# A change to a kernel

A Trainium2 kernel in raw Bass. Each change is traced through the code before it is run; then its result is given, and at the end why.

## The inputs

The reference program's inputs, by name, type and shape:

~~~text
L0_attn_x: float32 [2, 1024, 128]
L0_attn_w_down_q: float32 [64, 128]
L0_attn_w_down_kv: float32 [64, 128]
L0_attn_w_up_q: float32 [1024, 64]
L0_attn_w_up_k: float32 [1024, 64]
L0_attn_w_up_v: float32 [1024, 64]
L0_attn_w_out: float32 [128, 1024]
L0_attn_ln_scale: float32 [128]
L0_attn_ln_bias: float32 [128]
L0_ffn_gate_w: float32 [128, 8]
L0_ffn_gate_b: float32 [8]
L0_ffn_w1: float32 [8, 128, 512]
L0_ffn_b1: float32 [8, 512]
L0_ffn_w2: float32 [8, 512, 128]
L0_ffn_b2: float32 [8, 128]
L0_c: float32 [2, 128]
L0_wmod: float32 [128, 768]
~~~

## The kernel

This version passes the check below. Parts that the changes do not touch are left out, as marked.

~~~python
from contextlib import ExitStack
import numpy as np
import concourse.bass as bass
from concourse import mybir
ALU = mybir.AluOpType
ACT = mybir.ActivationFunctionType
AX = mybir.AxisListType
F32 = mybir.dt.float32
F32R = mybir.dt.float32r
I32 = mybir.dt.int32
P = 128
B, S, D = 2, 1024, 128
# ... lines 13 to 21 left out
E, F = 8, 512
NSL = TB + E - 1
GS = 3
NY = 16
NR = 4
NI = 10
NG = B * NSL // GS
NA = NG // B
FOLD = H // 2 * D + F // P + D
WROW = F + F // P + D
PAD = 4
ROW = D + PAD + D
# ... lines 34 to 36 left out
def ge(eng, sem, value):
    if value > 0:
        eng.wait_ge(sem, value)
def build(nc, t, out):
    ctx = ExitStack()
    with ctx:
# ... lines 43 to 48 left out
        h0_row = sb("h0", [P, NT, ROW])
        h0 = h0_row[:, :, 0:D]
        x_sb = h0_row[:, :, D + PAD:ROW]
# ... lines 52 to 63 left out
        mod = sb("mod", [P, B, 6, D])
# ... lines 65 to 80 left out
        w2_all = big[:, 0:F * E].rearrange("p (e n) -> p e n", e=E)
# ... lines 82 to 101 left out
        xs_row = sb("xs_row", [P, 2, GS, ROW])
# ... lines 103 to 106 left out
        xs_dram = [nc.dram_tensor(f"xs_dram{b}", [NSL * P, ROW], F32, kind="Internal").ap() for b in range(B)]
# ... lines 108 to 120 left out
        ring += [p_flat[:, n * WROW:(n + 1) * WROW] for n in range(NI - 6)]
        w1_sb = [r[:, 0:F] for r in ring]
        b1_sb = [r[:, F:F + F // P] for r in ring]
        b2_sb = [r[:, F + F // P:WROW] for r in ring]
        ys = [c_all[:].rearrange("p t d -> p (t d)")[:, n * D:(n + 1) * D] for n in range(8)]
        ys += [p_flat[:, (NI - 6) * WROW + n * D:(NI - 6) * WROW + (n + 1) * D] for n in range(NY - 8)]
        xT = [moe[:, n, :] for n in range(2)]
        xs = [xs_row[:, n, :, :] for n in range(2)]
        xs += [hT[:, n * GS * ROW:(n + 1) * GS * ROW].rearrange("p (t d) -> p t d", d=ROW) for n in range(2)]
# ... lines 130 to 133 left out
        zero = sb("zero", [P, D + PAD])
        tri = sb("tri", [P, P])
        ones_sq = sb("ones_sq", [P, P])
# ... lines 137 to 153 left out
        signals = {
            "cond_exp": "exp(-c) is there (scalar)",
            "cond_wide": "silu(c) as equal columns (vector)",
            "mod_product": "a part of the modulations is in PSUM (tensor)",
            "mod_copied": "and in SBUF (scalar)",
            "mod_scales": "1 is added to the scales (vector)",
            "gates": "the gates are kept away from zero (vector)",
            "residual": "a batch's x has its gated first block input (gpsimd)",
            "g_product": "half of the folded output weights is in PSUM (tensor)",
            "g_copied": "and in SBUF (scalar)",
            "g_gated": "one batch's, times its gate (gpsimd)",
            "var_ready": "variances of a batch's tokens, before the attention (vector)",
            "dev_ready": "their roots (scalar)",
            "inv_ready": "the inverse roots of batch 1's and its shifts (vector)",
# ... lines 168 to 171 left out
            "tile_norm_1": "the same for batch 1 (scalar)",
            "features_T": "four tiles transposed (tensor)",
            "features": "and scaled and biased in SBUF (scalar)",
            "latent_product": "a part of the latents (tensor)",
            "latent_hi": "its upper bits (scalar)",
            "latent_lo": "its lower bits (batch 0: vector, batch 1: gpsimd)",
            "latent_copied": "batch 1: the whole of it is in SBUF (scalar)",
            "value_product": "a batch's latents with tokens on partitions (tensor)",
            "values": "and in SBUF (scalar)",
# ... lines 181 to 184 left out
            "weights_split": "a step of the split of a pair's up projections (gpsimd)",
            "up_product": "a part of q or k and its swapped twin are in PSUM (tensor)",
            "turned": "a product with cos or sin (vector)",
            "swapped": "its halves of 32 rows changed places, in SBUF (scalar)",
            "rotated": "their sum: a part of the rotated q or k, in PSUM (vector)",
            "upper": "its upper bits (scalar)",
            "lower": "its lower bits; its banks are free (vector)",
            "up_copied": "pair 1: a part and its twin are in SBUF (scalar)",
            "pool_turned": "pair 1: a product with cos or sin (gpsimd)",
            "pool_rotated": "pair 1: their sum (gpsimd)",
            "pool_upper": "pair 1: its upper bits (scalar)",
            "pool_lower": "pair 1: its lower bits (gpsimd)",
            "max_product": "both heads' scores of 128 queries for the maxima (tensor)",
            "max_reduced": "their rows' maxima (vector)",
            "max_row": "both heads' maxima of half the queries, negated (vector)",
            "scores": "both heads' scores of a step, less the maximum (tensor)",
            "probs": "their probabilities (scalar)",
            "sums": "values times a step's probabilities, both heads (tensor)",
            "added": "a step is in the sums of probabilities (gpsimd)",
            "den_product": "a pair's denominators; half of the last pair's (tensor)",
            "den_read": "and read (scalar)",
            "den_columns": "half of the last pair's, queries on partitions (tensor)",
            "inverses": "denominators inverted (vector)",
            "sums_copied": "latent sums of half a pair are in SBUF (scalar)",
            "divided": "and divided (vector)",
            "out_product": "half a pair's share of the output (tensor)",
            "out_added": "and added to x (vector)",
            "var2_ready": "variances of batch 0's sums, then of batch 1's by halves (vector)",
            "inv2_step": "a step of batch 0's inverse roots (gpsimd)",
            "inv2_ready": "the inverse roots, batch 0's with their shifts (gpsimd)",
            "norm2_rows": "batch 0's sums normalised (scalar)",
            "norm2_scaled": "and scaled (gpsimd)",
            "norm2": "second block input: batch 0's (gpsimd), then batch 1's by halves (vector)",
            "norm2_T": "half of it transposed (tensor)",
            "norm2_features": "and in SBUF (scalar)",
            "logit_product": "a batch's logits (tensor)",
            "logits": "biased, less their maximum (vector)",
            "logit_exp": "their exponentials (scalar)",
            "counts": "running counts of the experts' tokens (vector)",
            "counts_before": "summed over partitions (tensor)",
            "weighted": "a batch's tokens times their score (vector)",
            "slots": "first a batch's slots, then its tiles' experts (vector)",
            "slots_T": "a tile of slots transposed (tensor)",
            "slots_in": "and in SBUF (scalar)",
            "hidden_product": "a tile's hidden layer (tensor)",
# ... lines 230 to 236 stand in the diff
        c_in, wmod_in, lns_in, down_in, rot_in, vo_in, gatew_in = [
            sem(n) for n in ("c_in", "wmod_in", "lns_in", "down_in", "rot_in", "vo_in", "gatew_in")]
        x_in = [sem(f"x_in{b}") for b in range(B)]
        up_in = sem("up_in")
        row_placed = [sem(f"row_placed{n}") for n in range(2)]
        den_cols_in, inv_out, inv_in = sem("den_cols_in"), sem("inv_out"), sem("inv_in")
        mod_col_in = sem("mod_col_in")
        zeros_out, scattered = sem("zeros_out"), sem("scattered")
        group_in = [sem(f"group_in{n}") for n in range(NR)]
        weights_in = sem("weights_in")
        expert_in = [sem(f"expert_in{n}") for n in range(NI)]
        tile_in = sem("tile_in")
        placed = [sem(f"placed{n}") for n in range(NY)]
        block = ctx.enter_context(nc.Block())
        LAST = NPAIR - 1
        def n_step(p, st):
            return NSTEP * p + st + 1
        def n_add(p, st):
            half, kt = divmod(st, TB)
            return 2 * (TB - 1) * p + (TB - 1) * half + max(kt, 1)
        def wait_adds(eng, p, st):
            eng.wait_ge(s["added"], n_add(p, st))
        def n_part(p, half):
            return 2 * p + half + 1
        def n_den(p, half=0):
            return p + 1 + (half if p == LAST else 0)
        def buf(p, half):
            return 2 if half else p % 2
        def quarter(j):
            return slice(32 * j, 32 * j + 32)
        def n_unit(q, u):
            return 4 * (q == 1) + u + 1 if q < 2 else 4 * (q - 1) + u + 1
        def n_up(q, u):
            return n_unit(q, u) + (4 if q >= 2 else 0)
        def uppers(q, n):
            return (s["pool_upper"], n - 4) if q == 1 else (s["upper"], n)
        def lowers(q):
            return (s["pool_lower"], 4) if q == 1 else (s["lower"], all_units(q))
        def all_units(q):
            return n_unit(q, 3)
        def n_swap(q, u):
            return 4 * (q - 2) + u + 1
        def unit_columns(q, u):
            w, half = UNITS[u]
            return w, slice(half * HALF, (half + 1) * HALF)
        def units_of_max(q, n):
            qt, kh = max_tile(n)
            return n_unit(q, max(UNITS.index((0, qt // 4)), UNITS.index((1, kh))))
        def max_tile(n):
# ... lines 286 to 292 stand in the diff
        V_BANK = [ps_m[:, 0, :], ps_m[:, 0, :]]
        U_BANKS = [(ps_s[:, 0, :], ps_s[:, 1, :]), (ps_s[:, 2, :], ps_s[:, 3, :]), (ps_m[:, 0, :], ps_m[:, 1, :]), (ps_o[:], ps_x[:])]
        def unit_banks(q, u):
            return U_BANKS[u] if q < 2 else (ps_x[:], tmp)
        last_banks = [(ps_m[:, 0, :], ps_x[:]), (ps_x[:], ps_m[:, 1, :])]
        Y_BANK = [ps_s[:, 3, :], ps_o[:], ps_x[:]]
        logit_bank = [ps_x[:], ps_m[:, 0, :]]
        count_bank = [ps_x[:], ps_m[:, 1, :]]
        def max_banks(q, n):
            return ps_s[:, 2 * (n % 2):2 * (n % 2) + 2, :] if q == 0 else ps_m[:]
        @block.tensor
        def _(pe):
            pe.wait_ge(s["cond_wide"], 1)
            pe.wait_ge(wmod_in, 16)
            for b in range(B):
                for n in range(2):
                    nc.tensor.matmul(ps_s[:, 2 * b + n, 0:3 * D], c_rep[:, b, :], wmod_sb[:, n * 3 * D:(n + 1) * 3 * D],
                                     start=True, stop=True).then_inc(s["mod_product"], 1)
            def folded():
                pe.wait_ge(vo_in, 32)
                for n, bank in enumerate((ps_m[:, 1, :], ps_o[:])):
                    for j in range(4):
                        for h in range(2):
                            head = 2 * (4 * n + j) + h
                            ins = nc.tensor.matmul(bank[64 * h:64 * h + 64, j * P:(j + 1) * P], wuv_sb[:, head, :],
                                                   wo_sb[:, head, :], start=True, stop=True)
# ... lines 319 to 358 left out
            def maxima(q, n):
# ... lines 360 to 363 left out
                ge(pe, s["max_reduced"], n - 1 if q == 0 else NMAX * q + n)
# ... lines 365 to 369 left out
            def score(p, st):
# ... lines 371 to 373 left out
                ge(pe, s["probs"], n_step(p, st) - 2)
# ... lines 375 to 393 left out
            def pv(p, st):
                half, kt = divmod(st, TB)
                pe.wait_ge(s["probs"], n_step(p, st))
                if kt == 0:
                    ge(pe, s["sums_copied"], 2 * p + half)
# ... lines 399 to 417 left out
            def den_columns(half):
                pe.wait_ge(s["den_read"], n_den(LAST, half))
                ge(pe, s["out_added"], n_part(LAST, 0) if half else 0)
# ... lines 421 to 435 left out
            def outputs(p, half, bank):
# ... lines 437 to 475 left out
            def h2_features(b, g):
                pe.wait_ge(s["norm2"], g + 2 if b else 1)
                bank = ps_m[:, g, :] if b else ps_x[:]
                if b == 0:
                    pe.wait_ge(*lowers(LAST))
                    ge(pe, s["norm2_features"], g)
# ... lines 482 to 493 left out
            def counts_before(b):
# ... lines 495 to 497 left out
                nc.tensor.matmul(count_bank[b][:, E:2 * E], ones_sq[:], last_tile, start=True, stop=True).then_inc(s["counts_before"], 1)
            for p in range(NPAIR):
                for g in range(NGRP):
# ... lines 501 to 523 left out
                    if p == LAST:
# ... lines 525 to 530 left out
                        if g == 5:
                            outputs(p - 1, 0, ps_s[:, 3, :])
                            outputs(p - 1, 1, ps_x[:])
# ... lines 534 to 536 left out
                    elif p > 0:
# ... lines 538 to 541 left out
                        if g == 4:
                            outputs(p - 1, 0, ps_s[:, 3, :])
                        if g == 6:
                            outputs(p - 1, 1, ps_s[:, 3, :])
            pe.wait_ge(s["probs"], NSTEP * NPAIR)
            den_steps(NSTEP - 2)
            pv(LAST, NSTEP - 2)
            pv(LAST, NSTEP - 1)
            den_columns(1)
            def slots_T(i, k):
                g = k // GS
                if k == NA * GS:
                    pe.wait_ge(tile_in, 16)
                elif k % GS == 0 or k == NA * GS + 1:
                    pe.wait_ge(group_in[g % NR], 16 * (g // NR + 1))
                ge(pe, s["slots_in"], k)
                nc.tensor.transpose(ps_s[:, 2, 0:P], xs[g % NR][:, k % GS, 0:D], ident[:]).then_inc(s["slots_T"], 1)
            expert = {}
            def up_e(i, k):
                if k % (NA * GS) == 0:
                    pe.wait_ge(s["slots"], 2 * (k // (NA * GS)) + 2)
                    pe.wait_ge(weights_in, 16 * E)
                expert[k] = pe.value_load(eid[0:1, k:k + 1], min_val=0, max_val=E - 1)
                pe.wait_ge(s["slots_in"], k + 1)
                pe.wait_ge(expert_in[i], 16 * (k // NI + 1))
                ge(pe, s["hidden"], k - 1)
                for c in range(4):
                    ins = nc.tensor.matmul(ps_s[:, i % 2, c * P:(c + 1) * P], w1_sb[i][:, c * P:(c + 1) * P], xT[i % 2],
                                           start=True, stop=True)
                ins.then_inc(s["hidden_product"], 1)
            def down_e(i, k):
                pe.wait_ge(s["hidden"], k + 1)
                ge(pe, s["y_copied"], k - 2)
# ... lines 575 to 583 stand in the diff
            for k in range(NG * GS):
                up_e(k % NI, k)
                if k == T_LOG[1]:
                    logits(1, (1,))
                if k + 1 < NG * GS and k + 1 != NA * GS:
                    slots_T((k + 1) % NI, k + 1)
                if k and k != NA * GS:
                    down_e((k - 1) % NI, k - 1)
                if k == NA * GS - 1:
                    down_e(k % NI, k)
                    slots_T((k + 1) % NI, k + 1)
                if k in T_FEAT:
                    h2_features(1, T_FEAT.index(k))
                if k == T_LOG[0]:
                    logits(1, (0,))
                if k == T_CN:
                    counts_before(1)
            down_e((NG * GS - 1) % NI, NG * GS - 1)
        @block.scalar
        def _(act):
            act.wait_ge(c_in, 16)
            nc.scalar.activation(c_e[:, 0, :], c_col[:], ACT.Exp, scale=-1.0).then_inc(s["cond_exp"], 1)
            def root(n):
                act.wait_ge(s["var_ready"], n)
                ts = slice(0, TB) if n <= 2 else slice(TB, NT)
                nc.scalar.activation(sd[:, 1, ts], sd[:, 0, ts], ACT.Sqrt).then_inc(s["dev_ready"], 1)
            root(1)
            for n in range(4):
                act.wait_ge(s["mod_product"], n + 1)
                dst = mod[:, n // 2, 3 * (n % 2):3 * (n % 2) + 3, :].rearrange("p a d -> p (a d)")
                nc.scalar.copy(dst, ps_s[:, n, 0:3 * D]).then_inc(s["mod_copied"], 1)
# ... lines 615 to 623 left out
            def folded_out():
                for n, bank in enumerate((ps_m[:, 1, :], ps_o[:])):
                    act.wait_ge(s["g_product"], n + 1)
                    nc.scalar.copy(g_raw[:, n * HALF:(n + 1) * HALF], bank).then_inc(s["g_copied"], 1)
# ... lines 628 to 633 left out
            def latent_upper(n):
# ... lines 635 to 637 left out
                nc.scalar.copy((cq, ck)[w][:, c:c + HALF], C_BANK[n]).then_inc(s["latent_hi"], 1)
                if n >= 4:
                    nc.scalar.copy(latent_raw[n - 4], C_BANK[n][64:128, :]).then_inc(s["latent_copied"], 1)
            def values_out(b):
                act.wait_ge(s["value_product"], b + 1)
                nc.scalar.copy(c_all[:, TB * b:TB * b + TB, :].rearrange("p a l -> p (a l)"), V_BANK[b]).then_inc(s["values"], 1)
            def upper(q, u):
# ... lines 645 to 648 left out
                nc.scalar.copy(hi_of[w][:, q % 3, c], unit_banks(q, u)[0]).then_inc(s["upper"], 1)
            def swap(q, u):
                act.wait_ge(s["up_product"], n_up(q, u))
                act.wait_ge(s["rotated"], n_unit(q, u) - 1)
                for j in range(4):
                    ins = nc.scalar.copy(tmp[quarter(j), :], ps_x[quarter(j ^ 1), :])
# ... lines 655 to 664 left out
            def o_out(p, half):
                act.wait_ge(s["sums"], NSTEP * p + TB * half + TB)
                ge(act, s["out_product"], n_part(p, half) - (2 if half else 4))
                nc.scalar.copy(ou[:, buf(p, half), :], ps_o[:]).then_inc(s["sums_copied"], 1)
            def den_out(p, bank, half=0):
                act.wait_ge(s["den_product"], n_den(p, half))
                ge(act, den_cols_in, 64 * p)
                ge(act, s["den_columns"], half)
                nc.scalar.copy(den[:], bank).then_inc(s["den_read"], 1)
# ... lines 674 to 677 left out
            def up_copy(u):
                act.wait_ge(s["up_product"], n_unit(1, u))
                straight, swapped = unit_banks(1, u)
                nc.scalar.copy(turn_a[u], straight)
                nc.scalar.copy(turn_b[u], swapped).then_inc(s["up_copied"], 1)
            def upper_1(u):
                w, c = unit_columns(1, u)
                act.wait_ge(s["pool_rotated"], u + 1)
                nc.scalar.copy(hi_of[w][:, 1, c], turn_a[u]).then_inc(s["pool_upper"], 1)
# ... lines 687 to 709 left out
            def h2_rows(tiles):
                act.wait_ge(s["inv2_ready"], 1)
                for k in tiles:
# ... lines 713 to 715 left out
            def h2T_out(b, g):
# ... lines 717 to 721 left out
                else:
                    ins = nc.scalar.copy(to, ps_m[:, g, :] if b else ps_x[:])
# ... lines 724 to 738 left out
                    expo(p, 2 * g + 1)
                    if g % 2 and p + 2 <= LAST:
                        swap(p + 2, g // 2)
                    if g == 0 and p > 0:
                        o_out(p - 1, 1)
                    if g == 4:
                        o_out(p, 0)
                    if p == HP + 2 and g in (3, 4, 5, 6):
                        h2_rows(range(2 * g - 6, 2 * g - 4))
                    if p == LAST - 1 and g in (2, 3):
                        h2T_out(0, g - 2)
                    if p == LAST and g == 0:
                        exp_logits(0)
            den_out(LAST, ps_m[:, 1, :], 1)
            o_out(LAST, 1)
            def hidden(i, k):
                act.wait_ge(s["hidden_product"], k + 1)
                ge(act, s["y_product"], k - 1)
                for c in range(4):
                    ins = nc.scalar.activation(hid[i % 2][:, c * P:(c + 1) * P], ps_s[:, i % 2, c * P:(c + 1) * P], ACT.Relu,
                                               bias=b1_sb[i][:, c:c + 1])
                ins.then_inc(s["hidden"], 1)
            def slots_out(i, k):
                act.wait_ge(s["slots_T"], k + 1)
                ge(act, s["hidden_product"], k - 1)
                nc.scalar.copy(xT[i % 2], ps_s[:, 2, 0:P]).then_inc(s["slots_in"], 1)
            def y_out(i, k):
                act.wait_ge(s["y_product"], k + 1)
                nc.scalar.copy(ys[k % NY], Y_BANK[k % 3][:, 0:D]).then_inc(s["y_copied"], 1)
            slots_out(0, 0)
            for k in range(NA * GS):
                if k + 1 < NA * GS:
                    slots_out((k + 1) % NI, k + 1)
                hidden(k % NI, k)
                if 0 < k <= T_DVE:
                    y_out((k - 1) % NI, k - 1)
                if k in T_FEAT:
                    h2T_out(1, T_FEAT.index(k))
                if k == T_LOG[1]:
                    exp_logits(1)
            for k in range(NA * GS, NG * GS):
                slots_out(k % NI, k)
                if k > NA * GS:
                    hidden((k - 1) % NI, k - 1)
            hidden((NG * GS - 1) % NI, NG * GS - 1)
        @block.gpsimd
        def _(pool):
            V = nc.gpsimd
            V.memset(ident[:], 0.0).then_inc(s["pool_step"], 1)
            pool.wait_ge(s["pool_step"], 1)
            V.affine_select(out=ident[:], in_=ident[:], compare_op=ALU.not_equal, fill=1.0, base=0,
                            pattern=[[-1, P]], channel_multiplier=1).then_inc(s["tables"], 1)
            V.memset(ones_sq[:], 1.0)
            V.memset(half_neg[:], -0.5)
            V.memset(again[:], 1.0).then_inc(s["pool_step"], 1)
            V.memset(zero[:, 0:D], 0.0)
            V.memset(zero[:, D:D + PAD].bitcast(I32), 1 << 20).then_inc(s["pool_step"], 1)
            V.iota(h0_row[:, :, D:D + PAD].bitcast(I32), [[P, NT], [0, PAD]], base=0, channel_multiplier=1)
            pool.wait_ge(s["pool_step"], 3)
            V.memset(again[:].rearrange("p (e t) -> p e t", e=E)[:, :, 0:1], 0.0)
            V.affine_select(out=tri[:], in_=ones_sq[:], compare_op=ALU.is_gt, fill=0.0, base=0,
# ... lines 800 to 804 left out
            def split(q):
# ... lines 806 to 808 left out
                tiles = lambda a: a.rearrange("p w a c -> p (w a) c")
                hi, lo, whole = tiles(wh[:, q % 2, :, :, :]), tiles(wl[:, q % 2, :, :, :]), tiles(wu[:])
                if q >= 2:
                    hi, lo, whole = wh[:, q % 2, :, 0, :], wl[:, q % 2, :, 0, :], wu[:, :, 0, :]
                one = ones_sq[:].unsqueeze(1).to_broadcast([P, 4 if q < 2 else 2, P])
                V.tensor_tensor(hi, whole, one, ALU.mult).then_inc(s["weights_split"], 1)
# ... lines 815 to 818 left out
            def wide(b, m):
                return mod[:, b, m:m + 1, :].to_broadcast([P, TB, D])
            def gated(b):
                pool.wait_ge(s["g_copied"], 2)
                pool.wait_ge(s["value_product"], b + 1)
                V.tensor_tensor(g_all[:, b, :, :], g_raw.rearrange("p (j d) -> p j d", d=D),
                                mod[:, b, 2:3, :].to_broadcast([P, HP, D]), ALU.mult).then_inc(s["g_gated"], 1)
            def residual(b, step):
                tb = slice(b * TB, (b + 1) * TB)
                if step == 0:
                    pool.wait_ge(s["tile_norm_1" if b else "tile_norm"], TB)
                    V.tensor_tensor(h0[:, tb, :], h0[:, tb, :], wide(b, 2), ALU.mult).then_inc(s["residual"], 1)
                else:
                    pool.wait_ge(s["residual"], 2 * b + 1)
                    V.tensor_tensor(x_sb[:, tb, :], x_sb[:, tb, :], h0[:, tb, :], ALU.add).then_inc(s["residual"], 1)
            def modulate(step):
# ... lines 835 to 840 left out
                V.tensor_tensor(hb, hb, wide(1, 1 - step), (ALU.mult, ALU.add)[step]).then_inc(s["modulated"], 1)
# ... lines 842 to 851 left out
            def turn_1(u):
# ... lines 853 to 857 left out
                V.tensor_tensor(a, a, cos_sb[:, c], ALU.mult).then_inc(s["pool_turned"], 1)
                V.tensor_tensor(b, b, sin_sb[:, c], ALU.mult).then_inc(s["pool_turned"], 1)
                pool.wait_ge(s["pool_turned"], 2 * u + 2)
                V.tensor_tensor(a, a, b, ALU.add).then_inc(s["pool_rotated"], 1)
# ... lines 862 to 874 left out
            def add(p, st):
                half, kt = divmod(st, TB)
                pool.wait_ge(s["probs"], n_step(p, st))
                if kt == 1:
                    first = probs[:, (st - 1) % 4, :, :]
                    ge(pool, s["den_product"], n_den(p + half - 2))
                else:
                    first = acc[:, buf(p, half), :, :]
                    pool.wait_ge(s["added"], n_add(p, st) - 1)
                V.tensor_tensor(acc[:, buf(p, half), :, :], first, probs[:, st % 4, :, :], ALU.add).then_inc(s["added"], 1)
            def inverse_root_0():
# ... lines 886 to 892 left out
                V.tensor_tensor(shift[:], mv[:, 0:TB, 0], v, ALU.mult).then_inc(step, 1)
                pool.wait_ge(step, 3)
                V.tensor_tensor(shift[:], zero[:, 0:TB], shift[:], ALU.subtract).then_inc(s["inv2_ready"], 1)
            def modulate_2(step):
# ... lines 897 to 901 left out
                V.tensor_tensor(hb, hb, wide(0, 4 - step), (ALU.mult, ALU.add)[step]).then_inc(s[("norm2_scaled", "norm2")[step]], 1)
# ... lines 903 to 905 left out
                V.tensor_tensor(v, v, half_neg[:, 0:4], ALU.pow).then_inc(s["inv2_ready"], 1)
            def scatter(b):
                pool.wait_ge(zeros_out, 16 * 2 * B)
                pool.wait_ge(s["slots"], 2 * b + 1)
                for k in range(b * TB, (b + 1) * TB):
                    pool.wait_ge(s["weighted"], k + 1)
                    nc.gpsimd.indirect_dma_start(out=xs_dram[b], out_offset=bass.IndirectOffsetOnAxis(ap=slot[:, k:k + 1], axis=0),
                                                 in_=h0_row[:, k, :], in_offset=None).then_inc(scattered, 16)
            for p in range(LAST):
                for st in range(NSTEP):
                    if st % TB:
                        add(p, st)
                    if st == 0 and p == HP + 2:
                        inverse_root_0()
                    if st == 0 and p in (HP + 3, HP + 4):
                        modulate_2(p - HP - 3)
                    if st == TB and p + 3 <= LAST:
                        split(p + 3)
                    if st == 0 and 1 <= p <= 4:
                        pool.wait_ge(s["added"], n_add(p - 1, NSTEP - 1))
                        latent_lower(p + 3)
                        pool.wait_ge(s["latent_lo"], p + 4)
                    if st == 0 and p < 4:
                        residual(p // 2, p % 2)
                    if st == 0 and p == 4:
# ... lines 931 to 946 stand in the diff
            seq = [0]
            V = nc.vector
            def then(ins):
                seq[0] += 1
                ins.then_inc(s["vector_step"], 1)
                dve.wait_ge(s["vector_step"], seq[0])
            V.memset(ones[:], 1.0)
            V.memset(one_row[:].bitcast(F32), 0.0)
            then(V.memset(neg_row[:].bitcast(F32), 0.0))
            V.memset(one_row[0:1, :].bitcast(F32), 1.0)
            V.memset(one_row[64:65, :].bitcast(F32), 1.0).then_inc(s["constants"], 1)
            then(V.memset(head_row[:], 0.0))
            for n in range(4):
                V.memset(head_row[32 * n:32 * n + 1, n // 2:n // 2 + 1], 1.0)
            def statistics(src, tiles):
                for k in tiles:
                    ins = V.bn_stats(bst[:, k, :], src[:, k, :])
                then(ins)
                for k in tiles:
                    ins = V.bn_aggr(mv[:, k, :], bst[:, k, :])
                then(ins)
                ts = slice(tiles[0], tiles[-1] + 1)
                V.tensor_scalar_add(sd[:, 0, ts], mv[:, ts, 1], EPS).then_inc(s["var_ready"], 1)
            def inverse(tiles, n):
                ts = slice(tiles[0], tiles[-1] + 1)
                dve.wait_ge(s["dev_ready"], n)
                then(V.reciprocal(sd[:, 0, ts], sd[:, 1, ts]))
                if n >= 3:
                    V.scalar_tensor_tensor(out=shift[:], in0=mv[:, ts, 0], scalar=-1.0, in1=sd[:, 0, ts],
                                           op0=ALU.mult, op1=ALU.mult).then_inc(s["inv_ready"], 1)
            def normalise(dst, src, tiles):
                for k in tiles:
                    ins = V.tensor_scalar(dst[:, k, :], src[:, k, :], mv[:, k, 0:1], sd[:, 0, k:k + 1],
                                          ALU.subtract, ALU.mult)
# ... lines 981 to 988 left out
            then(V.tensor_tensor(c_e[:, 0, :], c_e[:, 2, :], c_col[:], ALU.mult))
# ... lines 990 to 1000 left out
            then(V.scalar_tensor_tensor(out=hb, in0=mod_now(1), scalar=1.0, in1=hb, op0=ALU.add, op1=ALU.mult))
            then(V.tensor_tensor(hb, hb, mod_now(0), ALU.add))
# ... lines 1003 to 1013 left out
            def turn(q, u):
# ... lines 1015 to 1018 left out
                V.tensor_tensor(straight, straight, cos_sb[:, c], ALU.mult).then_inc(s["turned"], 1)
                part = tmp[:, 0:c.stop - c.start]
                ge(dve, s["rotated"], n - 1)
                V.tensor_tensor(part, swapped, sin_sb[:, c], ALU.mult).then_inc(s["turned"], 1)
                dve.wait_ge(s["turned"], 2 * n)
                V.tensor_tensor(straight, straight, part, ALU.add).then_inc(s["rotated"], 1)
            def turn_cos(q, u):
                straight, swapped = unit_banks(q, u)
                dve.wait_ge(s["swapped"], n_swap(q, u))
                V.tensor_tensor(straight, straight, cos_sb[:, unit_columns(q, u)[1]], ALU.mult).then_inc(s["turned"], 1)
            def turn_sin(q, u):
                straight, swapped = unit_banks(q, u)
                V.tensor_tensor(swapped, swapped, sin_sb[:, unit_columns(q, u)[1]], ALU.mult).then_inc(s["turned"], 1)
            def turn_sum(q, u):
# ... lines 1033 to 1035 left out
                V.tensor_tensor(straight, straight, swapped, ALU.add).then_inc(s["rotated"], 1)
# ... lines 1037 to 1041 left out
            def reduce_max(q, n):
                qt, kh = max_tile(n)
                dve.wait_ge(s["max_product"], NMAX * q + n + 1)
                ge(dve, s["max_row"], 2 * q + n // TB - 1)
                V.reduce_max(mx[:, :, kh, qt], max_banks(q, n), AX.X).then_inc(s["max_reduced"], 1)
            def neg_max(q, half):
                dve.wait_ge(s["max_reduced"], NMAX * q + TB * (half + 1))
                ge(dve, row_placed[half], 128 * q)
# ... lines 1050 to 1055 left out
            V.tensor_scalar_add(mod[:, :, 1:5:3, :], mod[:, :, 1:5:3, :], 1.0).then_inc(s["mod_scales"], 1)
            gates = mod[:, :, 2:6:3, :]
            then(V.tensor_scalar(g_tmp, gates, 0.0, 2.0, ALU.is_ge, ALU.mult))
            then(V.tensor_scalar(g_abs, gates, -1.0, 0.25, ALU.mult, ALU.max))
            then(V.tensor_tensor(gates, gates, g_abs, ALU.max))
            V.scalar_tensor_tensor(out=gates, in0=g_tmp, scalar=-1.0, in1=gates,
                                   op0=ALU.add, op1=ALU.mult).then_inc(s["gates"], 1)
# ... lines 1063 to 1082 left out
            def divide(p, half):
# ... lines 1084 to 1086 left out
                V.tensor_tensor(o, o, rr[:, half, :], ALU.mult).then_inc(s["divided"], 1)
            def out_add(p, half, bank):
# ... lines 1089 to 1093 left out
                V.tensor_tensor(xt, xt, bank.rearrange("p (t d) -> p t d", d=D), ALU.add).then_inc(s["out_added"], 1)
# ... lines 1095 to 1097 left out
            def out_add_last(half):
                dve.wait_ge(s["out_product"], n_part(LAST, half))
                dve.wait_ge(s["inverses"], n_den(LAST, half))
                for h in range(2):
                    for n in range(4):
                        xt = x_sb[:, TB + 4 * half + n, :]
                        ins = V.scalar_tensor_tensor(out=xt, in0=last_banks[half][h][:, n * P:(n + 1) * P],
                                                     scalar=rc_col[:, half, 2 * n + h:2 * n + h + 1], in1=xt,
                                                     op0=ALU.mult, op1=ALU.add)
# ... lines 1107 to 1110 left out
            def block_stats(tiles):
                for k in tiles:
                    ins = V.bn_stats(bst[:, k, :], x_sb[:, k, :])
                then(ins)
            def block_norm(tiles):
                for k in tiles:
                    ins = V.bn_aggr(mv[:, k, :], bst[:, k, :])
                if tiles[0] < TB:
# ... lines 1119 to 1121 left out
                ts = slice(tiles[0], tiles[-1] + 1)
                V.tensor_scalar_add(sd[:, 0, ts], mv[:, ts, 1], EPS).then_inc(s["var2_ready"], 1)
            def block_out(half):
                tiles = T1[4 * half:4 * half + 4]
                ts = slice(tiles[0], tiles[-1] + 1)
                wide = lambda m: mod[:, 1, m:m + 1, :].to_broadcast([P, 4, D])
                dve.wait_ge(s["inv2_ready"], half + 2)
                for k in tiles:
                    ins = V.tensor_scalar(h2[:, k, :], x_sb[:, k, :], mv[:, k, 0:1], sd[:, 0, k:k + 1],
                                          ALU.subtract, ALU.mult)
# ... lines 1132 to 1136 left out
                then(V.tensor_tensor(h2[:, ts, :], h2[:, ts, :], wide(4), ALU.mult))
                V.tensor_tensor(h2[:, ts, :], h2[:, ts, :], wide(3), ALU.add).then_inc(s["norm2"], 1)
                dve.wait_ge(s["norm2"], 2)
            def block_rows():
                dve.wait_ge(s["norm2_T"], 4)
                ts = slice(T1[4], T1[7] + 1)
                wide = lambda m: mod[:, 1, m:m + 1, :].to_broadcast([P, 4, D])
                then(V.tensor_tensor(h2[:, ts, :], h2[:, ts, :], wide(4), ALU.mult))
                then(V.tensor_tensor(h2[:, ts, :], h2[:, ts, :], wide(3), ALU.add))
# ... lines 1146 to 1149 left out
            def judge(b):
# ... lines 1151 to 1155 left out
                then(V.tensor_tensor(r[2], by_tok(logit_bank[b][:, 0:TB * E]), row(gb_sb[:]), ALU.add))
                then(V.reduce_max(rs[:, 0, :], r[2], AX.X))
                V.tensor_tensor(r[0], r[2], tok(rs[:, 0, :]), ALU.subtract).then_inc(s["logits"], 1)
            def choose(b):
                r = [by_tok(rt[b][:, n, :]) for n in range(8)]
                dve.wait_ge(s["logits"], b + 1)
                then(V.scalar_tensor_tensor(out=r[4], in0=r[0], scalar=0.0, in1=row(rev[:]), op0=ALU.is_equal, op1=ALU.mult))
# ... lines 1163 to 1166 left out
                then(V.scalar_tensor_tensor(out=r[6], in0=r[5], scalar=-2.0, in1=r[1], op0=ALU.mult, op1=ALU.add))
# ... lines 1168 to 1170 left out
                V.tensor_tensor(rs[:, 7, :], rs[:, 5, :], rs[:, 2, :], ALU.mult)
                then(V.tensor_tensor(r[7], r[7], row(rev[:]), ALU.mult))
                V.tensor_scalar(rs[:, 8, :], rs[:, 7, :], 0.0, 100.0, ALU.is_le, ALU.mult)
                then(V.reduce_max(rs[:, 6, :], r[7], AX.X))
                then(V.tensor_tensor(rs[:, 9, :], rs[:, 6, :], rs[:, 8, :], ALU.add))
# ... lines 1176 to 1179 left out
                V.tensor_tensor_scan(count, again[:], one_hot, 0.0, ALU.mult, ALU.add).then_inc(s["counts"], 1)
                V.tensor_tensor(rs[:, 3, :], rs[:, 9, :], rs[:, 4, :], ALU.is_lt)
                then(V.tensor_tensor(rs[:, 5, :], rs[:, 9, :], rs[:, 4, :], ALU.is_ge))
                V.tensor_tensor(rs[:, 7, :], rs[:, 7, :], rs[:, 3, :], ALU.mult)
                then(V.tensor_tensor(rs[:, 5, :], rs[:, 2, :], rs[:, 5, :], ALU.mult))
                then(V.tensor_tensor(rs[:, 10, :], rs[:, 7, :], rs[:, 5, :], ALU.add))
                dve.wait_ge(s["counts"], b + 1)
            def scaled(b):
                for k in range(b * TB, (b + 1) * TB):
                    V.tensor_scalar(xw[:, k, :], h2[:, k, :], rs[:, 10, k - b * TB:k - b * TB + 1], None,
                                    ALU.mult).then_inc(s["weighted"], 1)
            def find_slots(b):
# ... lines 1192 to 1197 left out
                then(V.tensor_tensor_scan(cn[:, 3, :], ones_sq[:, 0:E], cn[:, 2, :], 0.0, ALU.mult, ALU.add))
                then(V.tensor_tensor(cn[:, 4, :], cn[:, 3, :], cn[:, 2, :], ALU.subtract))
                then(V.scalar_tensor_tensor(out=cn[:, 5, :], in0=cn[:, 4, :], scalar=float(P), in1=before,
                                            op0=ALU.mult, op1=ALU.add))
                then(V.tensor_tensor(by_exp(at), by_exp(count), cn[:, 5, :].unsqueeze(2).to_broadcast([P, E, TB]), ALU.add))
                then(V.tensor_tensor(at, at, one_hot, ALU.mult))
# ... lines 1204 to 1240 left out
                        if g in (2, 4):
                            block_stats(T0[2 * g - 4:2 * g])
                        if g == 6:
                            block_norm(T0)
            p = LAST
            judge(0)
            choose(0)
            recip(p - 1)
            find_slots(0)
            divide(p - 1, 0)
            divide(p - 1, 1)
            out_add(p - 1, 0, ps_s[:, 3, :])
            out_add(p - 1, 1, ps_x[:])
            recip_last(0)
            for half in range(2):
                out_add_last(half)
                block_stats(T1[4 * half:4 * half + 4])
                block_norm(T1[4 * half:4 * half + 4])
                block_out(half)
                if half == 0:
                    recip_last(1)
            def y_out(i, k):
                dve.wait_ge(s["y_product"], k + 1)
                ge(dve, placed[k % NY], 16 * (k // NY))
                y = ys[k % NY]
                V.tensor_tensor(y, Y_BANK[k % 3][:, 0:D], b2_sb[i], ALU.add).then_inc(s["y_copied"], 1)
                finish(k)
            def finish(k):
                dve.wait_ge(s["y_copied"], k + 1)
                y = ys[k % NY]
                then(V.tensor_tensor(y, y, mod[:, k // (NA * GS), 5, :], ALU.mult))
                V.tensor_tensor(y, y, xs[k // GS % NR][:, k % GS, D + PAD:ROW], ALU.add).then_inc(s["finished"], 1)
            def token_ids(g):
                if g == NA:
                    dve.wait_ge(tile_in, 16)
                dve.wait_ge(group_in[g % NR], 16 * (g // NR + 1))
# ... lines 1277 to 1292 stand in the diff
                y_out(k % NI, k)
            for k in range(NA * GS, NG * GS):
                if k % GS == 0:
                    token_ids(k // GS)
                if k > NA * GS:
                    y_out((k - 1) % NI, k - 1)
            y_out((NG * GS - 1) % NI, NG * GS - 1)
        @block.sync
        def _(sp):
            def weights(q):
                ge(sp, s["weights_split"], 2 * q)
                sp.dma_start(wu[:], t["wqk"][q % HP]).then_inc(up_in, 16)
            def max_rows(q, half):
                sp.wait_ge(s["max_row"], 2 * q + half + 1)
                if q >= 2:
                    sp.wait_ge(s["scores"], n_step(q - 2, TB * half + TB - 1))
                for h in range(2):
                    for n in range(4):
                        row = neg_row[64 * h:64 * h + 1, q % 2, half * HALF + n * P:half * HALF + (n + 1) * P]
                        sp.dma_start(row.bitcast(F32), nm[:, half, h, n:n + 1].bitcast(F32)).then_inc(row_placed[half], 16)
            def den_cols(p, halves):
                sp.wait_ge(s["den_read"], n_den(p))
                ge(sp, s["inverses"], p)
                for half in halves:
                    for h in range(2):
                        j = 32 * (2 * half + h)
# ... lines 1319 to 1330 left out
            def expert_weights(e0, e1):
                for e in range(e0, e1):
                    sp.dma_start(w2_all[:, e, :], t["expert_w2"][e]).then_inc(weights_in, 16)
            def tokens(g):
# ... lines 1335 to 1337 left out
            tokens(0)
            tokens(1)
# ... lines 1340 to 1343 left out
            tokens(2)
            tokens(3)
# ... lines 1346 to 1353 left out
            for b in range(B):
                sp.dma_start(xs_dram[b][:, 0:D + PAD].rearrange("(t p) d -> p t d", p=P),
                             zero[:].unsqueeze(1).to_broadcast([P, NSL, D + PAD])).then_inc(zeros_out, 16)
                sp.dma_start(xs_dram[b][:, D + PAD:ROW].rearrange("(t p) d -> p t d", p=P),
                             zero[:, 0:D].unsqueeze(1).to_broadcast([P, NSL, D])).then_inc(zeros_out, 16)
            weights(2)
            sp.wait_ge(s["constants"], 1)
            max_rows(0, 0)
            max_rows(0, 1)
            weights(3)
            for p in range(NPAIR):
                if p > 0:
                    max_rows(p, 1)
                    if p == LAST:
                        sp.wait_ge(s["rotated"], all_units(LAST))
                        sp.wait_ge(s["weights_split"], 2 * NPAIR)
                        sp.wait_ge(s["g_gated"], B)
                        expert_weights(0, E)
                    den_cols(p - 1, (0, 1))
                    inv_rows(p - 1, (0, 1))
                    inv_spread(p - 1, (0, 1))
                if p < LAST:
                    max_rows(p + 1, 0)
                if p + 4 <= LAST:
                    weights(p + 4)
                if p == 1:
                    sp.wait_ge(s["mod_scales"], 1)
                    for n in range(2):
                        sp.dma_start(mod_col[:, n:n + 1], mod[0:1, 1, 3 + n, :]).then_inc(mod_col_in, 16)
# ... lines 1383 to 1388 stand in the diff
            def slots_in(g):
# ... lines 1390 to 1396 stand in the diff
                    sp.dma_start(xs[g % NR][:, 0:1, :], rows[:, 0:1, :]).then_inc(tile_in, 16)
                    sp.dma_start(xs[g % NR][:, 1:GS, :], rows[:, 1:GS, :]).then_inc(group_in[g % NR], 16)
                else:
                    sp.dma_start(xs[g % NR], rows).then_inc(group_in[g % NR], 16)
            sp.wait_ge(s["divided"], n_part(LAST - 1, 1))
            sp.wait_ge(s["slots"], 2)
            for g in range(NG):
                if g == NA:
                    sp.wait_ge(s["slots"], 4)
                if g != NA:
                    slots_in(g)
                for k in range(GS * g, GS * g + GS):
                    expert_data(k)
                if g == NA:
                    slots_in(g)
            for n in range(NY):
                sp.wait_ge(placed[n], 16 * ((NG * GS - 1 - n) // NY + 1))
def tables():
    inv_freq = 1.0 / 10000.0 ** (np.arange(0, DH, 2, dtype=np.float32) / DH)
    freqs = np.outer(np.arange(S, dtype=np.float32), inv_freq)
    cos = np.concatenate([np.cos(freqs), np.cos(freqs)], -1)[:, ::2].T
    sin = np.concatenate([np.sin(freqs), np.sin(freqs)], -1)[:, ::2].T
    return (np.ascontiguousarray(np.concatenate([cos] * 4), dtype=np.float32),
            np.ascontiguousarray(np.concatenate([-sin, sin] * 2), dtype=np.float32))
def layout(i):
# ... lines 1422 to 1444 left out
def kernel(**inputs):
    import concourse.bacc as bacc
    from concourse.bass_utils import run_bass_kernel_spmd
# ... lines 1448 to 1455 left out
~~~

## The check

Each version is built for the chip and then run in the instruction-level simulator with its race detector on. The run must end, and the outputs must be finite and agree with the reference within bounds. A version can fail by a data race, a semaphore race, a deadlock, NaN or inf, wrong values, a read of memory that it has not written, or a refusal by the build. The simulator fills memory that was never written with NaN and refuses most reads of bytes that still belong to an earlier tile.

## Change 1, to the kernel above

~~~diff
--- before.py
+++ after.py
@@ -230,7 +230,10 @@
             "hidden": "with bias and relu (scalar)",
             "y_product": "a tile's outputs (tensor)",
             "y_copied": "and in SBUF (scalar, from tile T_DVE on vector with b2)",
-            "finished": "times the gate, plus the tokens' x (vector)",
+            "finished": "times the gate, plus the tokens' x, from tile T_DVE on (vector)",
+            "early_bias": "the first T_DVE tiles' outputs have b2 (gpsimd)",
+            "early_gate": "and their gate (gpsimd)",
+            "early_finished": "and the tokens' x (gpsimd)",
             "token_ids": "the tokens of a group's slots (vector)",
         }
         s = {n: sem("s_" + n) for n in signals}
@@ -286,7 +289,10 @@
             return 4 * (n // TB) + n % TB // 2, n % 2
         def rows(h):
             return slice(64 * h, 64 * h + 64)
-        T_FEAT, T_LOG, T_CN, T_SCAT, T_DVE = (0, 2), (1, 3), 5, 3, 6
+        def wait_finished(eng, n):
+            ge(eng, s["early_finished"], min(n, T_DVE))
+            ge(eng, s["finished"], n - T_DVE)
+        T_FEAT, T_LOG, T_CN, T_SCAT, T_DVE = (0, 2), (1, 3), 5, 5, 5
         T_BANK = [ps_s[:, 0, :], ps_s[:, 1, :], ps_m[:, 0, :], ps_m[:, 1, :]]
         C_BANK = [ps_s[:, 2, :], ps_s[:, 3, :], ps_s[:, 0, :], ps_s[:, 1, :],
                   ps_m[:, 0, :], ps_m[:, 1, :], ps_o[:], ps_x[:]]
@@ -575,9 +581,7 @@
                 y = Y_BANK[k % 3][:, 0:D]
                 for c in range(4):
                     ins = nc.tensor.matmul(y, hid[i % 2][:, c * P:(c + 1) * P],
-                                           w2_all[:, expert[k], c * P:(c + 1) * P], start=(c == 0), stop=(c == 3 and k >= T_DVE))
-                if k < T_DVE:
-                    ins = nc.tensor.matmul(y, ones_sq[0:1, :], b2_sb[i][0:1, :], start=False, stop=True)
+                                           w2_all[:, expert[k], c * P:(c + 1) * P], start=(c == 0), stop=(c == 3))
                 ins.then_inc(s["y_product"], 1)
             slots_T(0, 0)
             last_outputs(1)
@@ -931,16 +935,26 @@
                         gated(1)
             def place(k):
                 pool.wait_ge(s["token_ids"], k // GS + 1)
-                pool.wait_ge(s["finished"], k + 1)
+                wait_finished(pool, k + 1)
                 nc.gpsimd.indirect_dma_start(out=out, out_offset=bass.IndirectOffsetOnAxis(ap=token[:, k:k + 1], axis=0),
                                              in_=ys[k % NY], in_offset=None, bounds_check=NT * P - 1,
                                              oob_is_err=False).then_inc(placed[k % NY], 16)
+            def early_finish(k):
+                y = ys[k % NY]
+                pool.wait_ge(s["y_copied"], k + 1)
+                V.tensor_tensor(y, y, b2_sb[k % NI], ALU.add).then_inc(s["early_bias"], 1)
+                pool.wait_ge(s["early_bias"], k + 1)
+                V.tensor_tensor(y, y, mod[:, 0, 5, :], ALU.mult).then_inc(s["early_gate"], 1)
+                pool.wait_ge(s["early_gate"], k + 1)
+                V.tensor_tensor(y, y, xs[k // GS % NR][:, k % GS, D + PAD:ROW], ALU.add).then_inc(s["early_finished"], 1)
             scatter(0)
             inverse_root(0)
             inverse_root(1)
             for k in range(NG * GS):
                 if k == T_SCAT:
                     scatter(1)
+                if k < T_DVE:
+                    early_finish(k)
                 place(k)
         @block.vector
         def _(dve):
@@ -1277,16 +1291,10 @@
                 V.tensor_copy(token[:, GS * g:GS * g + GS], xs[g % NR][:, :, D].bitcast(I32)).then_inc(s["token_ids"], 1)
             token_ids(0)
             token_ids(1)
-            finish(0)
-            finish(1)
             block_rows()
             judge(1)
             choose(1)
-            finish(2)
             find_slots(1)
-            finish(3)
-            finish(4)
-            finish(5)
             for k in range(T_DVE, NA * GS):
                 if k % GS == 0:
                     token_ids(k // GS)
@@ -1383,6 +1391,8 @@
             def expert_data(k):
                 if 6 <= k < NI:
                     sp.wait_ge(s["out_product"], n_part(LAST, 1))
+                if NI <= k < NI + T_DVE:
+                    sp.wait_ge(s["early_bias"], k - NI + 1)
                 ge(sp, s["y_copied"], k - NI + 1)
                 e = sp.value_load(eid[0:1, k:k + 1], min_val=0, max_val=E - 1)
                 sp.dma_start(ring[k % NI], t["experts"][e]).then_inc(expert_in[k % NI], 16)
@@ -1390,7 +1400,7 @@
                 b, n = divmod(g, NA)
                 if g in (2, 3):
                     sp.wait_ge(s["out_product"], n_part(LAST, 1))
-                ge(sp, s["finished"], GS * (g - 3))
+                wait_finished(sp, GS * (g - 3))
                 sp.wait_ge(scattered, 16 * TB * (b + 1))
                 rows = xs_dram[b][n * (GS * P):(n + 1) * (GS * P), :].rearrange("(t p) d -> p t d", p=P)
                 if g == NA:
~~~

### Trace

1. The hunks, in order.
 - Signals: `early_bias`, `early_gate` and `early_finished` are added, all gpsimd.
 - Constants: `wait_finished` is added; T_SCAT goes 3 to 5 and T_DVE 6 to 5.
 - `down_e`: the b2 matmul of early tiles goes, and `stop` becomes `c == 3`.
 - Pool: `early_finish(k)` works on `ys`, `b2_sb`, `mod` and `xs`; `place` uses `wait_finished`.
 - Vector: `finish(0)` to `finish(5)` go.
 - Sync: `expert_data` gains a wait on `early_bias`; `slots_in` uses `wait_finished`.

2. Sizes. S = 1024 and B = 2 give TB = 8 and NT = 16. NSL = 15, NG = 10, NA = 5, so there are 30 tiles. Early tiles are now 0 to 4.

3. `down_e`. The four matmuls c = 0..3 start at c = 0 and stop at c = 3, into `Y_BANK[k % 3]`. The last one carries `y_product`. The group is complete without b2, and b2 for k < 5 moves to Pool. For k >= 5 the vector `y_out` adds `b2_sb[i]`. Tile 5 used to get b2 in the matmul. It is now copied by vector `y_out(5)`, since the loop is `range(T_DVE, NA * GS)`, so it gets b2 once. Scalar copies under `if 0 < k <= T_DVE`: k = 1..5, tiles 0..4. Every tile is copied once.

4. Operands of `early_finish`. `ys`, `b2_sb`, `mod[:, 0, 5, :]` and `xs` are SBUF, each [128, 128], legal for GpSimd, which the Trainium skill bars from PSUM only. The three instructions are chained by `early_bias` k+1 and `early_gate` k+1, then `place` waits on `early_finished` k+1. Tiles 0..4 belong to batch 0, so `mod` index 0 is right.

5. Does the ring refill overwrite b2 while Pool reads it? `expert_data(10)` writes ring slot 0 and waits `early_bias` >= 1; k = 14 waits 5. For k = 15 the wait is `y_copied` >= 6, and tile 5's b2 read is the vector instruction that increments it. The refill of the early slots is guarded.

6. Is an `xs` slot reloaded too early? `slots_in(4)` calls `wait_finished(sp, 3)`: `early_finished` >= 3 and no wait on `finished`. `slots_in(5)` has n = 6: early 5, `finished` >= 1, that is tile 5. `slots_in(9)` has n = 18: early 5, finished 13. `place(5)` asks for early 5 and finished 1. The counts agree.

7. Can it lock up? Pool waits in `early_finish(0)` for `y_copied`, which needs scalar and tensor. These need group 0's rows, from `scatter(0)`, which precedes the loop. `scatter(1)` sits after `place(4)`, which needs `token_ids` >= 2, issued by vector before `block_rows`. The wait `slots` >= 3 is served by `find_slots(1)`, and no printed vector line there waits on Pool's early work. Groups 2 to 4 need only 128 of `scattered`; group 5 is the first to need batch 1. No cycle appears.

8. The removed vector block. `finish(k)` opened with `dve.wait_ge(s["y_copied"], k + 1)`. The old vector queue ran `finish(5)`, hence a wait for `y_copied` >= 6, before its own first increment in `y_out(6)`. The scalar increments and the vector increments of `y_copied` were ordered by that. Now vector reaches `y_out(5)` with only `dve.wait_ge(s["y_product"], 6)` and a `placed` wait of 0, skipped by `ge`. Does anything else put scalar's `y_out(4)` before it?

9. Follow `y_product` = 6. It comes from `down_e(5)`, which waits `hidden` >= 6 and `y_copied` >= 3. Scalar's trip k = 5 runs `slots_out(6)`, `hidden(5)`, then `y_out(4)`. So `hidden` = 6 comes before `y_out(4)` in scalar's own queue. ScalarE is strict FIFO by the Trainium skill's TensorE page, which covers `y_out(3)`, issued earlier, but not `y_out(4)`. The other tensor waits of trip k = 6 before `down_e(5)`: `up_e(6)` asks `slots_in` 7, `hidden` 5 and `expert_in`; `slots_T(7)` asks `slots_in` 7. All are produced before scalar's `y_out(4)`. `expert_data(6)` has a negative `y_copied` value, which `ge` skips.

10. Other vector waits in between. `block_rows` waits `norm2_T`. `judge(1)` and `choose(1)` follow logits and exponentials, which scalar issues at k = 3. `find_slots(1)` uses `counts_before(1)`, issued by tensor at k = 5 after `down_e(4)`; its waits (lines 1192 to 1197) are left out. Even a wait on `counts_before` 2 implies only `y_product` 5, not that scalar has copied tile 4. `down_e(4)` itself waits `y_copied` >= 2.

11. Consequence. Scalar's increments for tiles 0..3 make 4. The fifth can be scalar's for tile 4 or vector's for tile 5. Pool's `early_finish(4)` waits `y_copied` >= 5, so either increment meets it. In the second case Pool reads and rewrites `ys[4]` while scalar may still write it. The tensor wait in `down_e(7)`, `y_copied` >= 5, does not have this ambiguity: `hidden(7)`, waited for first and issued after `y_out(4)` on scalar, protects bank 1. Pool has no such second wait for tile 4.

12. Would timing hide it? Scalar's copy of tile 4 directly follows `hidden(5)`, while the vector path still needs four matmuls and an add. Simulated values would therefore probably be right. Timing is no ordering, however, and the detector judges order.

13. Remaining place: `early_finish(0)` to `early_finish(3)` wait 1..4. Vector's increment needs `hidden` 6, after `y_out(3)` in scalar's FIFO, so those four are unambiguous.

14. Weighing. Ring reuse, `xs` reuse, `place` and the bias arithmetic close. The open fault is the two-engine count on `y_copied`, whose order left with the removed `finish` calls. It holds on every schedule as an unordered pair of increments around one wait. The data overlap on `ys[4]` is its consequence and only possible on some schedules. The forecast is a semaphore race, with a data-race report as the lesser alternative.

Verdict before the run: it fails with a semaphore race (chance of passing: 10 in 100).

### Result

The version failed with a semaphore race.

~~~text
SemaphoreRace: DVE (I-11442) increments semaphore 177:s_y_copied from 5 to 6 and is not ordered after Pool (I-9392)'s wait for it >= 5, which can be met by Activation (I-8292) (incremented it to 5) and also by this update: on hardware the wait may pass after either.
~~~

## Trying a fix

Steps 8 to 11 found it: DVE's 5-to-6 increment is `y_out(5)`, Activation's to 5 is `y_out(4)`, and Pool's wait >= 5 is `early_finish(4)`. Vector can wait for `y_copied` >= `T_DVE` before its loop; this also settles the wait in `expert_data(14)`.

~~~diff
--- before.py
+++ after.py
@@ -1296,4 +1296,5 @@
             choose(1)
             find_slots(1)
+            dve.wait_ge(s["y_copied"], T_DVE)
             for k in range(T_DVE, NA * GS):
                 if k % GS == 0:
~~~

All five scalar increments now precede vector's first, so every later increment is ordered after those that Pool counted. No cycle is added: `y_out(5)` already needs `hidden(5)`, and scalar's `y_out(4)` follows it needing only `y_product` >= 5. `token_ids(0)` stays ahead of the `xs` reload through `place(0)`. The remaining risk is another order that the removed `finish` calls supplied to left-out lines, which seems smaller than the repaired fault. Chance of passing: 86 in 100.

The patched version passed the check.

The run confirms the build, the order and the values in the simulator; the patched version was not run on a chip. The patch cures the fault: `dve.wait_ge(s["y_copied"], T_DVE)` places scalar's five increments before vector's first. It keeps the whole change and gives up only the overlap of vector's `y_out(5)` with scalar's copy of tile 4.

## Why change 1 failed

A wait for a count is sound when every increment it did not count is ordered after the wait or after those it counted. The detector applies this rule. Before the change `finish(5)` supplied that order, and Pool did not wait on `y_copied` at all.

The Trainium skill's architecture page says that engines synchronize only through semaphores, so a chip could let Pool work on `ys[4]` before scalar's copy lands. On that schedule four matmuls and a vector add finish before one copy; it was not run.

The trace in hindsight. The forecast was right, and for the right cause. Step 8 decided it by listing the wait that left with `finish(5)`; steps 9 and 11 followed it to the count that the message reports. Step 9's "All are produced before" is too strong for `expert_in`: the DMA of `expert_data(6)` is not ordered before scalar's `y_out(4)`. It does not wait for that copy either, so the step's conclusion stands. The result settles step 10's doubt: the left-out lines 1192 to 1197 do not order the two increments. Step 7 also passed over left-out vector lines; the patched version's pass bears it out in the simulator. Step 12's order is the simulated one, since the message has scalar's increment make 5 and vector's make 6; the message reports no values, and on a chip the order was not run.

To carry over. When work moves off an engine that also increments a shared semaphore, list the waits that leave with it. Then check that each wait on that count, kept or added, cannot be met by the later writer's increment in place of the earlier one's.
